# Split-precision float32r scoring: high/low operand pairs, paired row transposes and a separate bias matmul

A Trainium2 kernel in raw Bass, reviewed for correctness before it was run.

## The reference

~~~python
import numpy as np
import jax
import jax.numpy as jnp
def _softmax(x, axis=-1):
    return jax.nn.softmax(x, axis=axis)
def _gelu(x):
    return jax.nn.gelu(x, approximate=True)
def _silu(x):
    return jax.nn.silu(x)
def _sigmoid(x):
    return jax.nn.sigmoid(x)
def _layernorm(x, axis=-1, eps=1e-05):
    m = jnp.mean(x, axis=axis, keepdims=True)
    v = jnp.var(x, axis=axis, keepdims=True)
    return (x - m) / jnp.sqrt(v + eps)
def _scatter_add(tgt, idx, src, axis=0):
    return tgt.at[idx].add(src)
def _segment_sum(src, seg, n):
    return jax.ops.segment_sum(src, seg, n)
kernel_name = 'mk_rec_standalone_d1_rec_r8_748985'
def setup_inputs(seed: int=0):
    np.random.seed(seed)
    _w = jnp.asarray
    def _rec_inputs():
        import jax
        import jax.numpy as jnp
        _rk = jax.random.key(seed)
        r_movie_id = jax.random.randint(jax.random.fold_in(_rk, 1), (2048, 1), 145, 999883, jnp.int32)
        r_target_movie_id = jax.random.randint(jax.random.fold_in(_rk, 2), (2048, 1), 238, 999973, jnp.int32)
        return (r_movie_id, r_target_movie_id)
    r_movie_id, r_target_movie_id = _rec_inputs()
    def _L0_rec_setup():
        import jax, jax.numpy as jnp
        import numpy as np
        VOCAB = 125000
        EMBED = 64
        BATCH = 1024
        NUM_SAMPLED = 1024
        NEG_INF = -1000000000.0
        def _log_uniform_expected_count(ids, num_sampled, range_max):
            idsf = ids.astype(jnp.float32)
            p = (jnp.log(idsf + 2.0) - jnp.log(idsf + 1.0)) / jnp.log(float(range_max) + 1.0)
            return -jnp.expm1(num_sampled * jnp.log1p(-p))
        key = jax.random.key(seed)
        k1, k2, k3, k4, k5, k6 = jax.random.split(key, 6)
        movie_id = jax.random.randint(k1, (BATCH, 1), 0, VOCAB, dtype=jnp.int32)
        target_movie_id = jax.random.randint(k2, (BATCH, 1), 0, VOCAB, dtype=jnp.int32)
        sampled_ids = jax.random.randint(k3, (NUM_SAMPLED,), 0, VOCAB, dtype=jnp.int32)
        front_emb = jax.random.normal(k4, (VOCAB, EMBED), dtype=jnp.float32) * 0.05
        after_emb = jax.random.normal(k5, (VOCAB, EMBED), dtype=jnp.float32) * 0.05
        after_bias = jax.random.normal(k6, (VOCAB,), dtype=jnp.float32) * 0.05
        return {'movie_id': movie_id, 'target_movie_id': target_movie_id, 'sampled_ids': sampled_ids, 'front_emb': front_emb, 'after_emb': after_emb, 'after_bias': after_bias}
    _L0_rec_all = _L0_rec_setup()
    _L0_rec_in = {k: v for k, v in _L0_rec_all.items() if k in ('sampled_ids', 'front_emb', 'after_emb', 'after_bias')}
    del _L0_rec_all
    return {'r_movie_id': r_movie_id, 'r_target_movie_id': r_target_movie_id, 'L0_rec_sampled_ids': _L0_rec_in['sampled_ids'], 'L0_rec_front_emb': _L0_rec_in['front_emb'], 'L0_rec_after_emb': _L0_rec_in['after_emb'], 'L0_rec_after_bias': _L0_rec_in['after_bias']}
def reference(r_movie_id, r_target_movie_id, L0_rec_sampled_ids, L0_rec_front_emb, L0_rec_after_emb, L0_rec_after_bias):
    import jax
    import jax.numpy as jnp
    def _L0_rec_ref(movie_id, target_movie_id, sampled_ids, front_emb, after_emb, after_bias):
        import jax, jax.numpy as jnp
        import numpy as np
        VOCAB = 125000
        EMBED = 64
        BATCH = 1024
        NUM_SAMPLED = 1024
        NEG_INF = -1000000000.0
        def _log_uniform_expected_count(ids, num_sampled, range_max):
            idsf = ids.astype(jnp.float32)
            p = (jnp.log(idsf + 2.0) - jnp.log(idsf + 1.0)) / jnp.log(float(range_max) + 1.0)
            return -jnp.expm1(num_sampled * jnp.log1p(-p))
        inputs = front_emb[movie_id[:, 0]]
        labels = target_movie_id[:, 0]
        true_w = after_emb[labels]
        true_b = after_bias[labels]
        samp_w = after_emb[sampled_ids]
        samp_b = after_bias[sampled_ids]
        true_logits = jnp.sum(inputs * true_w, axis=-1) + true_b
        sampled_logits = jnp.einsum('bd,sd->bs', inputs, samp_w) + samp_b
        true_logits = true_logits - jnp.log(_log_uniform_expected_count(labels, NUM_SAMPLED, VOCAB))
        sampled_logits = sampled_logits - jnp.log(_log_uniform_expected_count(sampled_ids, NUM_SAMPLED, VOCAB))[None, :]
        hits = sampled_ids[None, :] == labels[:, None]
        sampled_logits = jnp.where(hits, sampled_logits + NEG_INF, sampled_logits)
        logits = jnp.concatenate([true_logits[:, None], sampled_logits], axis=1)
        loss = jax.nn.logsumexp(logits, axis=1) - logits[:, 0]
        return loss
    y = _L0_rec_ref(r_movie_id, r_target_movie_id, L0_rec_sampled_ids, L0_rec_front_emb, L0_rec_after_emb, L0_rec_after_bias)
    return y
_drawn_inputs = setup_inputs
def setup_inputs(seed=0):
    import zlib
    import numpy as np
    out = dict(_drawn_inputs(seed))
    spreads = {}
    factors = {'L0_rec_front_emb': 8.0, 'L0_rec_after_emb': 8.0, 'L0_rec_after_bias': 7.005}
    for name, (base, spread) in spreads.items():
        noise = np.random.default_rng([zlib.crc32(name.encode()), seed]).standard_normal(out[name].shape)
        drawn = base * np.exp(spread * noise) if base else spread * noise
        out[name] = jnp.asarray(drawn.astype(out[name].dtype))
    for name, factor in factors.items():
        out[name] = (out[name] * factor).astype(out[name].dtype)
    return out
~~~

## The kernel before

This version passed the check below.

~~~python
import math
import numpy as np
import concourse.bass as bass
from concourse import mybir
from concourse.alu_op_type import AluOpType as ALU
from contextlib import ExitStack
P = 128
VOCAB = 125000
EMBED = 64
AUG = EMBED + 1
SAMPLES = 1024
BATCH = 2048
SAMPLE_TILES = SAMPLES // P
TILES = BATCH // P
NEG_INF = -1e9
SLOTS = 4
GROUP = 4
BANK = 512
CORR = SAMPLE_TILES + TILES
SQRT_HALF = 0.70710677
LOG_P = (0.070376836, -0.1151461, 0.116769984)
LOG_Q = (-0.12420141, 0.14249323, -0.16668057)
LOG_R = (0.20000714, -0.24999994, 0.3333333)
LN2_LOW, LN2_HIGH = -0.00021219444, 0.6933594
def log_uniform_loss(nc, ids, sample_row, front, after, out):
    f32, i32 = mybir.dt.float32, mybir.dt.int32
    ACT = mybir.ActivationFunctionType
    AX = mybir.AxisListType
    ctx = ExitStack()
    with ctx:
        def sb(name, shape, dt=f32):
            return ctx.enter_context(nc.sbuf_tensor(name, shape, dt))
        def sem(name):
            return ctx.enter_context(nc.semaphore(name))
        LAB = SAMPLE_TILES
        MOV = SAMPLE_TILES + TILES
        COLS = MOV + TILES
        id_cols = sb("id_cols", [P, COLS], i32)
        wrap = sb("wrap", [P, COLS])
        wrapped = sb("wrapped", [P, COLS])
        rows = sb("rows", [P, COLS], i32)
        label = sb("label", [P, TILES])
        neg_label = sb("neg_label", [P, TILES])
        sample_ids = sb("sample_ids", [P, SAMPLES], i32)
        ident = sb("ident", [P, P])
        neg_inf = sb("neg_inf", [P, 1])
        ln_big = sb("ln_big", [P, 1])
        w_rows = sb("w_rows", [P, SAMPLE_TILES, AUG])
        x_rows = sb("x_rows", [P, TILES, AUG])
        t_rows = sb("t_rows", [P, TILES, AUG])
        wT = sb("wT", [AUG, SAMPLES])
        xT = sb("xT", [AUG, 2, P])
        masks = sb("masks", [P, TILES, SAMPLES])
        prod = sb("prod", [P, TILES, AUG])
        x12 = sb("x12", [P, 2 * CORR])
        expo = sb("expo", [P, 2 * CORR], i32)
        mant_i = sb("mant_i", [P, 2 * CORR], i32)
        small = sb("small", [P, 2 * CORR])
        expf = sb("expf", [P, 2 * CORR])
        mk = sb("mk", [P, 2 * CORR])
        r = sb("r", [P, 2 * CORR])
        r2 = sb("r2", [P, 2 * CORR])
        r3 = sb("r3", [P, 2 * CORR])
        pa = sb("pa", [P, 2 * CORR])
        pq = sb("pq", [P, 2 * CORR])
        pr = sb("pr", [P, 2 * CORR])
        half = sb("half", [P, 2 * CORR])
        logs = sb("logs", [P, 2 * CORR])
        diff = sb("diff", [P, CORR])
        tt = sb("tt", [P, CORR])
        ser = sb("ser", [P, CORR])
        et = sb("et", [P, CORR])
        quot = sb("quot", [P, CORR])
        sel = sb("sel", [P, CORR], i32)
        neg_id = sb("neg_id", [P, CORR])
        log_count = sb("log_count", [P, CORR])
        row_max = sb("row_max", [P, 2, TILES])
        neg_max = sb("neg_max", [P, TILES])
        sums = sb("sums", [P, TILES])
        dots = sb("dots", [P, TILES])
        top = sb("top", [P, TILES])
        shifted = sb("shifted", [P, 2, TILES])
        weights = sb("weights", [P, 2, TILES])
        total = sb("total", [P, TILES])
        log_total = sb("log_total", [P, TILES])
        loss = sb("loss", [P, TILES])
        logits = ctx.enter_context(nc.psum_tensor("logits", [P, SLOTS, SAMPLES], f32))
        ids_in = sem("ids_in")
        row_in = sem("row_in")
        rows_ok = sem("rows_ok")
        consts_ok = sem("consts_ok")
        ident_step = sem("ident_step")
        ident_ok = sem("ident_ok")
        labels_ok = sem("labels_ok")
        w_in = sem("w_in")
        x_in = [sem(f"x_in{k}") for k in range(GROUP)]
        t_in = [sem(f"t_in{k}") for k in range(GROUP)]
        step = sem("step")
        t_ready = sem("t_ready")
        et_ok = sem("et_ok")
        quot_ok = sem("quot_ok")
        log_count_ok = sem("log_count_ok")
        w_ok = sem("w_ok")
        w_turned = sem("w_turned")
        wT_ok = sem("wT_ok")
        x_turned = sem("x_turned")
        x_copied = sem("x_copied")
        logits_ok = sem("logits_ok")
        act_mask = sem("act_mask")
        act_square = sem("act_square")
        dve_mask = sem("dve_mask")
        max_ok = sem("max_ok")
        neg_ok = sem("neg_ok")
        exp_ok = sem("exp_ok")
        dot_ok = sem("dot_ok")
        shifted_ok = sem("shifted_ok")
        weights_ok = sem("weights_ok")
        total_ok = sem("total_ok")
        log_ok = sem("log_ok")
        loss_ok = sem("loss_ok")
        out_ok = sem("out_ok")
        on_act = lambda t: t % 4 < 2
        act_masks = [t for t in range(TILES) if on_act(t)]
        dve_masks = [t for t in range(TILES) if not on_act(t)]
        block = ctx.enter_context(nc.Block())
        @block.sync
        def _(sp):
            sp.dma_start(id_cols[:, :], ids).then_inc(ids_in, 16)
            sp.dma_start(sample_ids[:, :], sample_row.rearrange("(a n) -> a n", a=1).to_broadcast([P, SAMPLES])).then_inc(row_in, 16)
            sp.wait_ge(loss_ok, 1)
            sp.dma_start(out.rearrange("(p t) -> p t", t=TILES), loss[:, :]).then_inc(out_ok, 16)
            sp.wait_ge(out_ok, 16)
        @block.gpsimd
        def _(pool):
            pool.memset(ident[:, :], 0.0).then_inc(ident_step, 1)
            pool.memset(x_rows[:, :, EMBED], 1.0).then_inc(consts_ok, 1)
            pool.wait_ge(ident_step, 1)
            pool.affine_select(out=ident[:, :], in_=ident[:, :], compare_op=ALU.not_equal, fill=1.0,
                               base=0, pattern=[[-1, P]], channel_multiplier=1).then_inc(ident_ok, 1)
            def gather(dst, table, col):
                return pool.indirect_dma_start(dst, None, table,
                                               bass.IndirectOffsetOnAxis(ap=rows[:, col:col + 1], axis=0))
            pool.wait_ge(rows_ok, 1)
            for j in range(SAMPLE_TILES):
                gather(w_rows[:, j, :], after, j).then_inc(w_in, 16)
            for t in range(TILES):
                g, k = divmod(t, GROUP)
                if g:
                    pool.wait_ge(x_in[k], 16 * g)
                    pool.wait_ge(t_in[k], 16 * g)
                gather(x_rows[:, t, 0:EMBED], front, MOV + t).then_inc(x_in[k], 16)
                gather(t_rows[:, t, :], after, LAB + t).then_inc(t_in[k], 16)
        @block.tensor
        def _(pe):
            pe.wait_ge(ident_ok, 1)
            pe.wait_ge(consts_ok, 1)
            def turn_x(t):
                g, k = divmod(t, GROUP)
                pe.wait_ge(x_in[k], 16 * (g + 1))
                if t >= SLOTS:
                    pe.wait_ge(exp_ok, t - SLOTS + 1)
                nc.tensor.transpose(logits[0:AUG, t % SLOTS, 0:P], x_rows[:, t, :], ident[:, :]).then_inc(x_turned, 1)
            pe.wait_ge(w_ok, 1)
            for j in range(SAMPLE_TILES):
                m = nc.tensor.transpose(logits[0:AUG, SLOTS - 1, j * P:(j + 1) * P], w_rows[:, j, :], ident[:, :])
                if j % 4 == 3:
                    m.then_inc(w_turned, 1)
            turn_x(0)
            pe.wait_ge(wT_ok, 2)
            for t in range(TILES):
                if t + 1 < TILES:
                    turn_x(t + 1)
                pe.wait_ge(x_copied, t + 1)
                for h in range(2):
                    m = nc.tensor.matmul(logits[:, t % SLOTS, h * BANK:(h + 1) * BANK], xT[:, t % 2, :],
                                         wT[:, h * BANK:(h + 1) * BANK], start=True, stop=True)
                m.then_inc(logits_ok, 1)
        @block.scalar
        def _(act):
            nc.scalar.preload_act_table_set("natural_log_exp_and_others")
            made = [0]
            def square(t):
                nc.scalar.activation(masks[:, t, :], sample_ids[:, :], ACT.Square,
                                     bias=neg_label[:, t:t + 1], scale=1.0).then_inc(act_square, 1)
            def hit(t):
                made[0] += 1
                act.wait_ge(act_square, made[0])
                nc.scalar.activation(masks[:, t, :], masks[:, t, :], ACT.Exp, bias=ln_big[:, 0:1],
                                     scale=-256.0).then_inc(act_mask, 1)
            act.wait_ge(row_in, 16)
            act.wait_ge(labels_ok, 1)
            square(act_masks[0])
            square(act_masks[1])
            hit(act_masks[0])
            act.wait_ge(t_ready, 1)
            nc.scalar.activation(et[:, :], tt[:, :], ACT.Exp, scale=-1.0).then_inc(et_ok, 1)
            hit(act_masks[1])
            square(act_masks[2])
            act.wait_ge(quot_ok, 1)
            nc.scalar.activation(log_count[:, :], quot[:, :], ACT.Ln).then_inc(log_count_ok, 1)
            hit(act_masks[2])
            square(act_masks[3])
            hit(act_masks[3])
            todo = list(act_masks[4:])
            act.wait_ge(w_turned, 1)
            nc.scalar.copy(wT[:, 0:BANK], logits[0:AUG, SLOTS - 1, 0:BANK]).then_inc(wT_ok, 1)
            def copy_x(t):
                act.wait_ge(x_turned, t + 1)
                if t >= 2:
                    act.wait_ge(logits_ok, t - 1)
                nc.scalar.copy(xT[:, t % 2, :], logits[0:AUG, t % SLOTS, 0:P]).then_inc(x_copied, 1)
            copy_x(0)
            for t in range(TILES):
                if t + 1 < TILES:
                    copy_x(t + 1)
                act.wait_ge(max_ok, t + 1)
                nc.scalar.activation(logits[:, t % SLOTS, :], logits[:, t % SLOTS, :], ACT.Exp, bias=neg_max[:, t:t + 1],
                                     accum_out=sums[:, t:t + 1]).then_inc(exp_ok, 1)
                if todo:
                    if t % 2 == 0:
                        square(todo[0])
                    else:
                        hit(todo.pop(0))
            act.wait_ge(shifted_ok, 1)
            nc.scalar.activation(weights[:, :, :], shifted[:, :, :], ACT.Exp).then_inc(weights_ok, 1)
            act.wait_ge(total_ok, 1)
            nc.scalar.activation(log_total[:, :], total[:, :], ACT.Ln).then_inc(log_ok, 1)
        @block.vector
        def _(dve):
            done = [0]
            V = nc.vector
            def link(ins):
                done[0] += 1
                ins.then_inc(step, 1)
                dve.wait_ge(step, done[0])
            dve.wait_ge(ids_in, 16)
            link(V.tensor_scalar(wrap[:, :], id_cols[:, :], 0.0, float(VOCAB), ALU.is_lt, ALU.mult))
            link(V.scalar_tensor_tensor(wrapped[:, :], id_cols[:, :], float(VOCAB - 1), wrap[:, :], ALU.min, ALU.add))
            V.tensor_scalar(rows[:, :], wrapped[:, :], 0.0, None, ALU.max).then_inc(rows_ok, 1)
            V.memset(neg_inf[:, :], -NEG_INF)
            V.memset(ln_big[:, :], math.log(-NEG_INF))
            V.tensor_scalar(label[:, :], id_cols[:, LAB:MOV], 1.0, None, ALU.mult)
            link(V.tensor_scalar(neg_label[:, :], id_cols[:, LAB:MOV], -1.0, None, ALU.mult))
            V.tensor_scalar(neg_id[:, :], id_cols[:, 0:CORR], 0.0, 3e38, ALU.min, ALU.mult).then_inc(labels_ok, 1)
            V.tensor_scalar(x12[:, 0:CORR], id_cols[:, 0:CORR], 1.0, None, ALU.add)
            link(V.tensor_scalar(x12[:, CORR:], id_cols[:, 0:CORR], 2.0, None, ALU.add))
            bits = x12[:, :].bitcast(i32)
            V.tensor_scalar(expo[:, :], bits, 23, None, ALU.logical_shift_right)
            link(V.tensor_scalar(mant_i[:, :], bits, 0x7fffff, 0x3f000000, ALU.bitwise_and, ALU.bitwise_or))
            m = mant_i[:, :].bitcast(f32)
            V.tensor_scalar(small[:, :], m, SQRT_HALF, None, ALU.is_lt)
            link(V.scalar_tensor_tensor(mk[:, :], m, SQRT_HALF, m, ALU.is_lt, ALU.mult))
            V.scalar_tensor_tensor(expf[:, :], expo[:, :], 126.0, small[:, :], ALU.subtract, ALU.subtract)
            link(V.scalar_tensor_tensor(r[:, :], m, 1.0, mk[:, :], ALU.subtract, ALU.add))
            V.tensor_scalar(pa[:, :], r[:, :], LOG_P[0], LOG_P[1], ALU.mult, ALU.add)
            V.tensor_scalar(pq[:, :], r[:, :], LOG_Q[0], LOG_Q[1], ALU.mult, ALU.add)
            V.tensor_scalar(pr[:, :], r[:, :], LOG_R[0], LOG_R[1], ALU.mult, ALU.add)
            link(V.tensor_tensor(r2[:, :], r[:, :], r[:, :], ALU.mult))
            V.tensor_tensor(pa[:, :], pa[:, :], r[:, :], ALU.mult)
            V.tensor_tensor(pq[:, :], pq[:, :], r[:, :], ALU.mult)
            V.tensor_tensor(pr[:, :], pr[:, :], r[:, :], ALU.mult)
            V.scalar_tensor_tensor(half[:, :], r2[:, :], -0.5, r[:, :], ALU.mult, ALU.add)
            link(V.tensor_tensor(r3[:, :], r2[:, :], r[:, :], ALU.mult))
            link(V.scalar_tensor_tensor(pa[:, :], pa[:, :], LOG_P[2], r3[:, :], ALU.add, ALU.mult))
            link(V.scalar_tensor_tensor(pa[:, :], pq[:, :], LOG_Q[2], pa[:, :], ALU.add, ALU.add))
            link(V.tensor_tensor(pa[:, :], pa[:, :], r3[:, :], ALU.mult))
            link(V.scalar_tensor_tensor(pa[:, :], pr[:, :], LOG_R[2], pa[:, :], ALU.add, ALU.add))
            link(V.tensor_tensor(pa[:, :], pa[:, :], r3[:, :], ALU.mult))
            link(V.scalar_tensor_tensor(pa[:, :], expf[:, :], LN2_LOW, pa[:, :], ALU.mult, ALU.add))
            link(V.tensor_tensor(half[:, :], half[:, :], pa[:, :], ALU.add))
            link(V.scalar_tensor_tensor(logs[:, :], expf[:, :], LN2_HIGH, half[:, :], ALU.mult, ALU.add))
            link(V.tensor_tensor(diff[:, :], logs[:, CORR:], logs[:, 0:CORR], ALU.subtract))
            log_range = math.log(VOCAB + 1.0)
            c = [SAMPLES / (n * log_range ** n) for n in range(1, 7)]
            link(V.tensor_scalar(tt[:, :], diff[:, :], c[5], c[4], ALU.mult, ALU.add))
            link(V.tensor_tensor(tt[:, :], tt[:, :], diff[:, :], ALU.mult))
            for n in (3, 2, 1):
                link(V.scalar_tensor_tensor(tt[:, :], tt[:, :], c[n], diff[:, :], ALU.add, ALU.mult))
            link(V.scalar_tensor_tensor(tt[:, :], tt[:, :], c[0], diff[:, :], ALU.add, ALU.mult))
            e = [(-1.0) ** n / math.factorial(n + 1) for n in range(8)]
            V.tensor_scalar(sel[:, :], tt[:, :], 0.5, None, ALU.is_lt).then_inc(t_ready, 1)
            link(V.tensor_scalar(ser[:, :], tt[:, :], e[7], e[6], ALU.mult, ALU.add))
            link(V.tensor_tensor(ser[:, :], ser[:, :], tt[:, :], ALU.mult))
            for n in (5, 4, 3, 2, 1, 0):
                link(V.scalar_tensor_tensor(ser[:, :], ser[:, :], e[n], tt[:, :], ALU.add, ALU.mult))
            dve.wait_ge(et_ok, 1)
            link(V.tensor_scalar(quot[:, :], et[:, :], -1.0, 1.0, ALU.mult, ALU.add))
            link(V.copy_predicated(quot[:, :], sel[:, :], ser[:, :]))
            V.tensor_tensor(quot[:, :], quot[:, :], neg_id[:, :], ALU.add).then_inc(quot_ok, 1)
            todo = list(dve_masks)
            def make_mask():
                if todo:
                    t = todo.pop(0)
                    V.scalar_tensor_tensor(masks[:, t, :], sample_ids[:, :], label[:, t:t + 1],
                                           neg_inf[:, 0:1].to_broadcast([P, SAMPLES]), ALU.is_equal,
                                           ALU.mult).then_inc(dve_mask, 1)
            dve.wait_ge(row_in, 16)
            for _ in range(3):
                make_mask()
            dve.wait_ge(log_count_ok, 1)
            dve.wait_ge(w_in, 16 * SAMPLE_TILES)
            V.tensor_tensor(w_rows[:, :, EMBED], w_rows[:, :, EMBED], log_count[:, 0:SAMPLE_TILES],
                            ALU.subtract).then_inc(w_ok, 1)
            dve.wait_ge(w_turned, 2)
            V.tensor_copy(wT[:, BANK:], logits[0:AUG, SLOTS - 1, BANK:]).then_inc(wT_ok, 1)
            dve.wait_ge(consts_ok, 1)
            def top_logit(t):
                dve.wait_ge(logits_ok, t + 1)
                if on_act(t):
                    dve.wait_ge(act_mask, act_masks.index(t) + 1)
                else:
                    dve.wait_ge(dve_mask, dve_masks.index(t) + 1)
                V.tensor_tensor_reduce(out=logits[:, t % SLOTS, :], in0=logits[:, t % SLOTS, :], in1=masks[:, t, :],
                                       scale=1.0, scalar=-3e38, op0=ALU.subtract, op1=ALU.max,
                                       accum_out=row_max[:, 0, t:t + 1]).then_inc(neg_ok, 1)
            def negate(t):
                dve.wait_ge(neg_ok, t + 1)
                V.tensor_scalar(neg_max[:, t:t + 1], row_max[:, 0, t:t + 1], -1.0, None, ALU.mult).then_inc(max_ok, 1)
            def dot(t):
                g, k = divmod(t, GROUP)
                dve.wait_ge(x_in[k], 16 * (g + 1))
                dve.wait_ge(t_in[k], 16 * (g + 1))
                V.tensor_tensor_reduce(out=prod[:, t, :], in0=x_rows[:, t, :], in1=t_rows[:, t, :],
                                       scale=1.0, scalar=0.0, op0=ALU.mult, op1=ALU.add,
                                       accum_out=dots[:, t:t + 1]).then_inc(dot_ok, 1)
            for t in range(TILES):
                top_logit(t)
                negate(t)
                make_mask()
                if t >= 2:
                    if t > 2:
                        dve.wait_ge(dot_ok, t - 2)
                    dot(t - 2)
            for t in (TILES - 2, TILES - 1):
                dve.wait_ge(dot_ok, t)
                dot(t)
            dve.wait_ge(dot_ok, TILES)
            link(V.tensor_tensor(row_max[:, 1, :], dots[:, :], log_count[:, SAMPLE_TILES:], ALU.subtract))
            link(V.tensor_tensor(top[:, :], row_max[:, 0, :], row_max[:, 1, :], ALU.max))
            V.tensor_tensor(shifted[:, 0, :], row_max[:, 0, :], top[:, :], ALU.subtract)
            V.tensor_tensor(shifted[:, 1, :], row_max[:, 1, :], top[:, :], ALU.subtract).then_inc(shifted_ok, 1)
            dve.wait_ge(weights_ok, 1)
            dve.wait_ge(exp_ok, TILES)
            link(V.tensor_tensor(total[:, :], sums[:, :], weights[:, 0, :], ALU.mult))
            V.tensor_tensor(total[:, :], total[:, :], weights[:, 1, :], ALU.add).then_inc(total_ok, 1)
            dve.wait_ge(log_ok, 1)
            V.tensor_tensor(loss[:, :], log_total[:, :], shifted[:, 1, :], ALU.subtract).then_inc(loss_ok, 1)
def kernel(**inputs):
    import concourse.bacc as bacc
    from concourse.bass_utils import run_bass_kernel_spmd as run
    nc = bacc.Bacc("TRN2", target_bir_lowering=False, num_devices=1)
    got = {k: np.asarray(v) for k, v in inputs.items()}
    sampled = got["L0_rec_sampled_ids"]
    arrays = {
        "ids": np.concatenate([sampled.reshape(SAMPLE_TILES, P).T, got["r_target_movie_id"].reshape(P, TILES),
                               got["r_movie_id"].reshape(P, TILES)], axis=1),
        "sample_row": sampled,
        "front": got["L0_rec_front_emb"],
        "after": np.concatenate([got["L0_rec_after_emb"], got["L0_rec_after_bias"].reshape(VOCAB, 1)], axis=1),
    }
    arrays = {k: np.ascontiguousarray(a) for k, a in arrays.items()}
    args = [nc.dram_tensor(k, a.shape, mybir.dt.from_np(a.dtype), kind="ExternalInput").ap()
            for k, a in arrays.items()]
    out = nc.dram_tensor("out", (BATCH,), mybir.dt.float32, kind="ExternalOutput").ap()
    log_uniform_loss(nc, *args, out)
    return run(nc, [arrays], core_ids=[0]).results[0]["out"]
~~~

## The change

The change replaces the fp32 score matmuls by float32r ones and keeps fp32-like accuracy by splitting each operand into a rounded high part and a remainder. The high and low halves of x are stacked along the 128-row contraction and multiplied by doubled w_high and by doubled w_low, and a two-row matmul against ones adds the split bias. Sample rows are prepared in quarters, and batch tiles are transposed and copied in pairs. Splitting, transposing, PSUM evacuation and mask building then overlap across PE, ACT, DVE and the gather queue.

~~~diff
--- before.py
+++ after.py
@@ -13,8 +13,10 @@
 SAMPLE_TILES = SAMPLES // P
 TILES = BATCH // P
 NEG_INF = -1e9
 SLOTS = 4
+PAIR = 2
+QUARTERS = 4
 GROUP = 4
 BANK = 512
 CORR = SAMPLE_TILES + TILES
 SQRT_HALF = 0.70710677
@@ -47,10 +49,19 @@
         ln_big = sb("ln_big", [P, 1])
         w_rows = sb("w_rows", [P, SAMPLE_TILES, AUG])
         x_rows = sb("x_rows", [P, TILES, AUG])
         t_rows = sb("t_rows", [P, TILES, AUG])
-        wT = sb("wT", [AUG, SAMPLES])
-        xT = sb("xT", [AUG, 2, P])
+        f32r = mybir.dt.float32r
+        w_high = sb("w_high", [P, SAMPLE_TILES, 2, EMBED], f32r)
+        w_low = sb("w_low", [P, SAMPLE_TILES, 2, EMBED], f32r)
+        wT_high = sb("wT_high", [P, SAMPLES], f32r)
+        wT_low = sb("wT_low", [P, SAMPLES], f32r)
+        x_split = sb("x_split", [P, 2, PAIR, 2, EMBED], f32r)
+        xT = sb("xT", [P, 2, PAIR * P], f32r)
+        b_cols = sb("b_cols", [P, SAMPLE_TILES])
+        b_split = sb("b_split", [P, SAMPLE_TILES, 2], f32r)
+        b_parts = sb("b_parts", [2, SAMPLES], f32r)
+        ones = sb("ones", [2, P], f32r)
         masks = sb("masks", [P, TILES, SAMPLES])
         prod = sb("prod", [P, TILES, AUG])
         x12 = sb("x12", [P, 2 * CORR])
         expo = sb("expo", [P, 2 * CORR], i32)
@@ -91,21 +102,28 @@
         consts_ok = sem("consts_ok")
         ident_step = sem("ident_step")
         ident_ok = sem("ident_ok")
         labels_ok = sem("labels_ok")
-        w_in = sem("w_in")
-        x_in = [sem(f"x_in{k}") for k in range(GROUP)]
+        w_in = [sem(f"w_in{q}") for q in range(QUARTERS)]
+        x_in = [sem(f"x_in{k}") for k in range(2)]
         t_in = [sem(f"t_in{k}") for k in range(GROUP)]
         step = sem("step")
         t_ready = sem("t_ready")
         et_ok = sem("et_ok")
         quot_ok = sem("quot_ok")
         log_count_ok = sem("log_count_ok")
-        w_ok = sem("w_ok")
+        w_high_ok = sem("w_high_ok")
+        w_low_ok = sem("w_low_ok")
         w_turned = sem("w_turned")
-        wT_ok = sem("wT_ok")
+        wT_high_ok = sem("wT_high_ok")
+        wT_low_ok = sem("wT_low_ok")
+        b_split_ok = sem("b_split_ok")
+        b_turned = sem("b_turned")
+        b_parts_ok = sem("b_parts_ok")
+        x_high_ok = sem("x_high_ok")
+        x_low_ok = sem("x_low_ok")
         x_turned = sem("x_turned")
-        x_copied = sem("x_copied")
+        xT_ok = sem("xT_ok")
         logits_ok = sem("logits_ok")
         act_mask = sem("act_mask")
         act_square = sem("act_square")
         dve_mask = sem("dve_mask")
@@ -141,41 +159,69 @@
                 return pool.indirect_dma_start(dst, None, table,
                                                bass.IndirectOffsetOnAxis(ap=rows[:, col:col + 1], axis=0))
             pool.wait_ge(rows_ok, 1)
             for j in range(SAMPLE_TILES):
-                gather(w_rows[:, j, :], after, j).then_inc(w_in, 16)
-            for t in range(TILES):
+                gather(w_rows[:, j, :], after, j).then_inc(w_in[j // 2], 16)
+            def x_pair(u):
+                if u >= 2:
+                    pool.wait_ge(x_in[u % 2], 32 * (u // 2))
+                for t in (2 * u, 2 * u + 1):
+                    gather(x_rows[:, t, 0:EMBED], front, MOV + t).then_inc(x_in[u % 2], 16)
+            def true_row(t):
                 g, k = divmod(t, GROUP)
                 if g:
-                    pool.wait_ge(x_in[k], 16 * g)
                     pool.wait_ge(t_in[k], 16 * g)
-                gather(x_rows[:, t, 0:EMBED], front, MOV + t).then_inc(x_in[k], 16)
                 gather(t_rows[:, t, :], after, LAB + t).then_inc(t_in[k], 16)
+            x_pair(0)
+            for u in range(1, TILES // 2):
+                x_pair(u)
+                true_row(u - 1)
+            for t in range(TILES // 2 - 1, TILES):
+                true_row(t)
         @block.tensor
         def _(pe):
             pe.wait_ge(ident_ok, 1)
             pe.wait_ge(consts_ok, 1)
-            def turn_x(t):
-                g, k = divmod(t, GROUP)
-                pe.wait_ge(x_in[k], 16 * (g + 1))
-                if t >= SLOTS:
-                    pe.wait_ge(exp_ok, t - SLOTS + 1)
-                nc.tensor.transpose(logits[0:AUG, t % SLOTS, 0:P], x_rows[:, t, :], ident[:, :]).then_inc(x_turned, 1)
-            pe.wait_ge(w_ok, 1)
+            def turn_x(u):
+                pe.wait_ge(x_low_ok, u + 1)
+                if u >= 2:
+                    pe.wait_ge(exp_ok, 2 * u - 3)
+                for i in range(PAIR):
+                    m = nc.tensor.transpose(logits[:, 2 * u % SLOTS, i * P:(i + 1) * P],
+                                            x_split[:, u % 2, i].rearrange("p a d -> p (a d)").bitcast(f32), ident[:, :])
+                m.then_inc(x_turned, 1)
+            for q in range(QUARTERS):
+                pe.wait_ge(w_low_ok, q + 1)
+                for src, slot in ((w_high, 3), (w_low, 2)):
+                    for j in (2 * q, 2 * q + 1):
+                        m = nc.tensor.transpose(logits[:, slot, j * P:(j + 1) * P],
+                                                src[:, j].rearrange("p a d -> p (a d)").bitcast(f32), ident[:, :])
+                m.then_inc(w_turned, 1)
+            turn_x(0)
+            pe.wait_ge(b_split_ok, 1)
             for j in range(SAMPLE_TILES):
-                m = nc.tensor.transpose(logits[0:AUG, SLOTS - 1, j * P:(j + 1) * P], w_rows[:, j, :], ident[:, :])
-                if j % 4 == 3:
-                    m.then_inc(w_turned, 1)
-            turn_x(0)
-            pe.wait_ge(wT_ok, 2)
-            for t in range(TILES):
-                if t + 1 < TILES:
-                    turn_x(t + 1)
-                pe.wait_ge(x_copied, t + 1)
+                m = nc.tensor.transpose(logits[0:2, 1, j * P:(j + 1) * P], b_split[:, j, :].bitcast(f32), ident[:, :])
+            m.then_inc(b_turned, 1)
+            def score(t):
                 for h in range(2):
-                    m = nc.tensor.matmul(logits[:, t % SLOTS, h * BANK:(h + 1) * BANK], xT[:, t % 2, :],
-                                         wT[:, h * BANK:(h + 1) * BANK], start=True, stop=True)
+                    bank = slice(h * BANK, (h + 1) * BANK)
+                    o = logits[:, t % SLOTS, bank]
+                    x = xT[:, t // 2 % 2, t % 2 * P:(t % 2 + 1) * P]
+                    nc.tensor.matmul(o, x, wT_high[:, bank], start=True, stop=False)
+                    nc.tensor.matmul(o, x, wT_low[:, bank], start=False, stop=False)
+                    m = nc.tensor.matmul(o, ones[:, :], b_parts[:, bank], start=False, stop=True)
                 m.then_inc(logits_ok, 1)
+            pe.wait_ge(wT_high_ok, QUARTERS)
+            pe.wait_ge(wT_low_ok, QUARTERS)
+            pe.wait_ge(b_parts_ok, 2)
+            for u in range(TILES // 2):
+                pe.wait_ge(xT_ok, u + 1)
+                score(2 * u)
+                if u + 1 < TILES // 2:
+                    turn_x(u + 1)
+                if u >= 2:
+                    pe.wait_ge(exp_ok, 2 * u - 2)
+                score(2 * u + 1)
         @block.scalar
         def _(act):
             nc.scalar.preload_act_table_set("natural_log_exp_and_others")
             made = [0]
@@ -188,35 +234,58 @@
                 nc.scalar.activation(masks[:, t, :], masks[:, t, :], ACT.Exp, bias=ln_big[:, 0:1],
                                      scale=-256.0).then_inc(act_mask, 1)
             act.wait_ge(row_in, 16)
             act.wait_ge(labels_ok, 1)
+            def raise_w(q):
+                act.wait_ge(w_in[q], 32)
+                j = slice(2 * q, 2 * q + 2)
+                nc.scalar.copy(w_high[:, j], w_rows[:, j, 0:EMBED].rearrange("p j (a d) -> p j a d", a=1)
+                               .to_broadcast([P, 2, 2, EMBED])).then_inc(w_high_ok, 1)
+            def copy_w(q):
+                act.wait_ge(w_turned, q + 1)
+                c = slice(2 * q * P, (2 * q + 2) * P)
+                nc.scalar.copy(wT_high[:, c], logits[:, 3, c]).then_inc(wT_high_ok, 1)
+            def raise_x(u):
+                act.wait_ge(x_in[u % 2], 32 * (u // 2 + 1))
+                if u >= 2:
+                    act.wait_ge(x_turned, u - 1)
+                nc.scalar.copy(x_split[:, u % 2, :, 0, :], x_rows[:, 2 * u:2 * u + 2, 0:EMBED]).then_inc(x_high_ok, 1)
+            def copy_x(u):
+                act.wait_ge(x_turned, u + 1)
+                if u >= 2:
+                    act.wait_ge(logits_ok, 2 * u - 2)
+                nc.scalar.copy(xT[:, u % 2, :], logits[:, 2 * u % SLOTS, 0:PAIR * P]).then_inc(xT_ok, 1)
             square(act_masks[0])
-            square(act_masks[1])
             hit(act_masks[0])
             act.wait_ge(t_ready, 1)
             nc.scalar.activation(et[:, :], tt[:, :], ACT.Exp, scale=-1.0).then_inc(et_ok, 1)
-            hit(act_masks[1])
-            square(act_masks[2])
+            square(act_masks[1])
+            raise_w(0)
             act.wait_ge(quot_ok, 1)
             nc.scalar.activation(log_count[:, :], quot[:, :], ACT.Ln).then_inc(log_count_ok, 1)
+            hit(act_masks[1])
+            raise_w(1)
+            copy_w(0)
+            square(act_masks[2])
+            copy_w(1)
+            raise_w(2)
             hit(act_masks[2])
-            square(act_masks[3])
-            hit(act_masks[3])
-            todo = list(act_masks[4:])
-            act.wait_ge(w_turned, 1)
-            nc.scalar.copy(wT[:, 0:BANK], logits[0:AUG, SLOTS - 1, 0:BANK]).then_inc(wT_ok, 1)
-            def copy_x(t):
-                act.wait_ge(x_turned, t + 1)
-                if t >= 2:
-                    act.wait_ge(logits_ok, t - 1)
-                nc.scalar.copy(xT[:, t % 2, :], logits[0:AUG, t % SLOTS, 0:P]).then_inc(x_copied, 1)
+            copy_w(2)
+            todo = list(act_masks[3:])
+            raise_w(3)
+            copy_w(3)
+            raise_x(0)
             copy_x(0)
+            act.wait_ge(b_turned, 1)
+            nc.scalar.copy(b_parts[:, 0:BANK], logits[0:2, 1, 0:BANK]).then_inc(b_parts_ok, 1)
             for t in range(TILES):
-                if t + 1 < TILES:
-                    copy_x(t + 1)
+                if t % 2 == 0 and t + 2 < TILES:
+                    raise_x(t // 2 + 1)
                 act.wait_ge(max_ok, t + 1)
                 nc.scalar.activation(logits[:, t % SLOTS, :], logits[:, t % SLOTS, :], ACT.Exp, bias=neg_max[:, t:t + 1],
                                      accum_out=sums[:, t:t + 1]).then_inc(exp_ok, 1)
+                if t % 2 == 0 and t + 2 < TILES:
+                    copy_x(t // 2 + 1)
                 if todo:
                     if t % 2 == 0:
                         square(todo[0])
                     else:
@@ -293,17 +362,44 @@
                     t = todo.pop(0)
                     V.scalar_tensor_tensor(masks[:, t, :], sample_ids[:, :], label[:, t:t + 1],
                                            neg_inf[:, 0:1].to_broadcast([P, SAMPLES]), ALU.is_equal,
                                            ALU.mult).then_inc(dve_mask, 1)
+            V.memset(ones[:, :].bitcast(f32), 1.0)
             dve.wait_ge(row_in, 16)
-            for _ in range(3):
-                make_mask()
+            def lower_w(q):
+                dve.wait_ge(w_high_ok, q + 1)
+                for a in range(2):
+                    j = slice(2 * q, 2 * q + 2)
+                    m = V.tensor_tensor(w_low[:, j, a], w_rows[:, j, 0:EMBED], w_high[:, j, a].bitcast(f32), ALU.subtract)
+                m.then_inc(w_low_ok, 1)
+            def copy_w(q):
+                dve.wait_ge(w_turned, q + 1)
+                c = slice(2 * q * P, (2 * q + 2) * P)
+                V.tensor_copy(wT_low[:, c], logits[:, 2, c]).then_inc(wT_low_ok, 1)
+            def lower_x(u):
+                dve.wait_ge(x_high_ok, u + 1)
+                V.tensor_tensor(x_split[:, u % 2, :, 1, :], x_rows[:, 2 * u:2 * u + 2, 0:EMBED],
+                                x_split[:, u % 2, :, 0, :].bitcast(f32), ALU.subtract).then_inc(x_low_ok, 1)
+            make_mask()
+            lower_w(0)
+            copy_w(0)
+            make_mask()
+            lower_w(1)
+            copy_w(1)
+            make_mask()
+            lower_w(2)
+            copy_w(2)
+            make_mask()
+            lower_w(3)
             dve.wait_ge(log_count_ok, 1)
-            dve.wait_ge(w_in, 16 * SAMPLE_TILES)
-            V.tensor_tensor(w_rows[:, :, EMBED], w_rows[:, :, EMBED], log_count[:, 0:SAMPLE_TILES],
-                            ALU.subtract).then_inc(w_ok, 1)
-            dve.wait_ge(w_turned, 2)
-            V.tensor_copy(wT[:, BANK:], logits[0:AUG, SLOTS - 1, BANK:]).then_inc(wT_ok, 1)
+            dve.wait_ge(w_in[3], 32)
+            link(V.tensor_tensor(b_cols[:, :], w_rows[:, :, EMBED], log_count[:, 0:SAMPLE_TILES], ALU.subtract))
+            link(V.tensor_copy(b_split[:, :, 0], b_cols[:, :]))
+            V.tensor_tensor(b_split[:, :, 1], b_cols[:, :], b_split[:, :, 0].bitcast(f32), ALU.subtract).then_inc(b_split_ok, 1)
+            copy_w(3)
+            lower_x(0)
+            dve.wait_ge(b_turned, 1)
+            V.tensor_copy(b_parts[:, BANK:], logits[0:2, 1, BANK:]).then_inc(b_parts_ok, 1)
             dve.wait_ge(consts_ok, 1)
             def top_logit(t):
                 dve.wait_ge(logits_ok, t + 1)
                 if on_act(t):
@@ -317,23 +413,24 @@
                 dve.wait_ge(neg_ok, t + 1)
                 V.tensor_scalar(neg_max[:, t:t + 1], row_max[:, 0, t:t + 1], -1.0, None, ALU.mult).then_inc(max_ok, 1)
             def dot(t):
                 g, k = divmod(t, GROUP)
-                dve.wait_ge(x_in[k], 16 * (g + 1))
+                dve.wait_ge(x_in[t // 2 % 2], 32 * (t // 4 + 1))
                 dve.wait_ge(t_in[k], 16 * (g + 1))
                 V.tensor_tensor_reduce(out=prod[:, t, :], in0=x_rows[:, t, :], in1=t_rows[:, t, :],
                                        scale=1.0, scalar=0.0, op0=ALU.mult, op1=ALU.add,
                                        accum_out=dots[:, t:t + 1]).then_inc(dot_ok, 1)
+            dots_done = 0
             for t in range(TILES):
                 top_logit(t)
                 negate(t)
+                if t % 2 == 0 and t + 2 < TILES:
+                    lower_x(t // 2 + 1)
                 make_mask()
-                if t >= 2:
-                    if t > 2:
-                        dve.wait_ge(dot_ok, t - 2)
-                    dot(t - 2)
-            for t in (TILES - 2, TILES - 1):
-                dve.wait_ge(dot_ok, t)
+                if t >= 2 and t % 2:
+                    dot(dots_done)
+                    dots_done += 1
+            for t in range(dots_done, TILES):
                 dot(t)
             dve.wait_ge(dot_ok, TILES)
             link(V.tensor_tensor(row_max[:, 1, :], dots[:, :], log_count[:, SAMPLE_TILES:], ALU.subtract))
             link(V.tensor_tensor(top[:, :], row_max[:, 0, :], row_max[:, 1, :], ALU.max))
~~~

## The check

The check is the build for the chip, then a run in the instruction-level simulator with its race detector on. The run must end, and the outputs must be finite and agree with the reference within bounds. The ways it can end:

A. it passes
B. a data race: two accesses to the same memory (SBUF, PSUM or DRAM) that nothing orders, a PSUM bank conflict among them
C. a semaphore race: a wait that different increments can meet, or an increment or clear that is not ordered with a wait and can change what the wait sees
D. deadlock or hang: instructions wait on each other for ever, whether the build finds the cycle, the simulator stops, or the run times out
E. NaN or inf turns up in an output or on the way
F. wrong values: finite, but they differ from the reference by more than the check allows
G. a read of memory that was never written or still holds another tile's data, or an access out of bounds
H. the build refuses the kernel: no space, an operand or instruction that the hardware rules do not allow, or a check of the builder such as low-precision accumulation
I. the chip stops the program with an error

## The review, before the run

**Gathers.** Each `w_in[j // 2]` gets 2×16 and is awaited at 32. `x_pair(u)` waits `32 * (u // 2)` before it reuses a semaphore, so `raise_x` and `dot` thresholds of 32, 64, … are unambiguous. `true_row` covers 0..6 and then 7..15. Safe.

**Main-loop PSUM.** `logits` fills all eight banks, two per slot.
- `turn_x(u)` writes slot 2u%4 after `exp_ok >= 2u-3`, which is exp(2u-4) on the same slot.
- `score(2u)` waits `xT_ok` u+1, so the copy out of that slot is done.
- `score(2u+1)` waits `exp_ok >= 2u-2`, which is exp(2u-3) on the same slot.
- First use of slots 1, 2 and 3 follows `b_parts_ok` 2, `wT_low_ok` 4 and `wT_high_ok` 4. Safe.

**Double buffers.** `copy_x(u)` overwrites `xT[u%2]` after `logits_ok >= 2u-2`, so both scores of pair u-2 are done. `raise_x(u)` waits `x_turned >= u-1`, and `lower_x` inherits that through `x_high_ok`. Safe.

**Progress.** ACT runs `raise_x(u+1)` before exp(2u) and `copy_x(u+1)` after it. DVE runs `lower_x(u+1)` after `negate(2u)`, and PE turns after `score(2u)`. No cycle appears. The setup chain resolves, and `raise_x`, `lower_x` and `copy_x` all reach u=7.

**Masks.** ACT builds three before the loop; tile 5 is ready at t=1, then 8, 9, 12 and 13 at t=3, 5, 7 and 9. DVE starts with four. All arrive before `top_logit` needs them.

**Removed dot waits.** Each `dot` writes its own `prod` and `dots` columns, and the final wait is `dot_ok` 16. Safe.

**Numerics and initialisation.** The two wide products give (xh+xl)(wh+wl), and the two-row matmul adds bh+bl. Each group covers exactly one bank, with `start=True` only on its first matmul. Every PSUM range that is read has been written. SBUF use fits easily.

**Build.** `ones` is filled through `.bitcast(f32)` but read as float32r. A builder rule on how float32r operands are produced could object. The four-dimensional broadcast in `raise_w` is a smaller doubt.

**Least trusted: the weight quarters in PSUM.** The old code signalled at `j % 4 == 3`, a bank edge, so PE never wrote the bank being evacuated. A quarter is now 256 fp32 columns, half of a 512-column bank. In slot 3, quarters 0 and 1 share one bank and quarters 2 and 3 share the next.

- Slot 2 (DVE): `copy_w(0)` precedes `lower_w(1)` in DVE order. PE's quarter 1 waits `w_low_ok` 2, so it is ordered. Quarter 3 is ordered the same way.
- Slot 3, quarter 3 (ACT): `copy_w(2)` precedes `raise_w(3)`, which leads to `w_high_ok` 4, `w_low_ok` 4 and then PE. Ordered.
- Slot 3, quarter 1 (ACT): the order is `raise_w(1)` and then `copy_w(0)`. PE needs only `pe.wait_ge(w_low_ok, q + 1)` = 2, which reaches back to `raise_w(1)` and not to the copy after it. `copy_w(0)` signals only `wT_high_ok`, which PE awaits after all the transposes.

So PE's transposes into `logits[:, 3, 256:512]` and ACT's read of `logits[:, 3, 0:256]` share a bank and all four quadrants, with nothing ordering them. The columns are disjoint, but the Trainium skill's PSUM page says a PE write and a ScalarE access to one bank and quadrant collide even at different addresses, and that guarding must be by bank.

In likely timing the DVE mask between `copy_w(0)` and `lower_w(1)` keeps them about a microsecond apart. A detector that goes by overlap in time or by bytes would stay quiet. One that goes by order and bank reports it. Running `copy_w(0)` before `raise_w(1)` would close the gap.

Chances: A 30%, B 51%, C 2%, D 2%, E 1%, F 4%, G 1%, H 8%, I 1%.

Forecast: B

## The result

The version failed with a data race.

~~~text
PsumBankConflict: PSUM bank conflict (core 0): PE WRITE(logits) and the earlier Activation READ(logits) both use PSUM bank 6, partitions 0-31, and nothing orders them: the earlier instruction is Activation instruction #9 and engine PE is only synchronized with Activation instructions through #8. Two engines may not access one 2048-byte PSUM bank within the same 32-partition quadrant at the same time, reads included and whether or not their bytes overlap (here partitions 0-127 on Activation and 0-127 on PE): the bank is one single-ported RAM per partition and the hardware does not arbitrate. On trn2 the NEFF runs to completion and NRT reports TRAINIUM_NC_ERROR_TYPE_PSUM_COLLISION (NRT_EXEC_COMPLETED_WITH_ERR, code 1004), a colliding read can return corrupted data and a colliding Activation or DVE write is mostly dropped; measured for every pairing of a PE write, an Activation read or write and a DVE read or write in one block, clean across quadrants and across banks. Order the two with a semaphore wait, or put them on different banks. (neuron-cc's scheduler fences such pairs, in a pass concourse does not run; Tile serializes the accesses to each PSUM bank.)
Prior Instruction I-400 : ACT TensorCopy wait:S[w_turned]>=1 out=[dt.float32r@wT_high_set:[[1024, 128], [1, 256]]] in=[dt.float32@logits_set+3072:[[4096, 128], [1, 256]]]  update:S[wT_high_ok]++1
Current Instruction I-214 :  PE Matmult wait:S[w_low_ok]>=2 out=[dt.float32@logits_set+3328:[[4096, 128], [1, 128]]] in=[dt.float32@ident_set:[[128, 128], [1, 128]], dt.float32@w_high_set+256:[[1024, 128], [1, 128]]] start_tensor_calc=True stop_tensor_calc=True is_transpose=True tile_size=(128, 128) tile_position=(0, 0) 
~~~

## The repair

A later version passed the same check. Against the failing version:

~~~diff
--- before.py
+++ after.py
@@ -183,6 +183,9 @@
             pe.wait_ge(consts_ok, 1)
             def turn_x(u):
                 pe.wait_ge(x_low_ok, u + 1)
+                if u == 0:
+                    pe.wait_ge(wT_high_ok, 1)
+                    pe.wait_ge(wT_low_ok, 1)
                 if u >= 2:
                     pe.wait_ge(exp_ok, 2 * u - 3)
                 for i in range(PAIR):
@@ -191,13 +194,15 @@
                 m.then_inc(x_turned, 1)
             for q in range(QUARTERS):
                 pe.wait_ge(w_low_ok, q + 1)
-                for src, slot in ((w_high, 3), (w_low, 2)):
-                    for j in (2 * q, 2 * q + 1):
-                        m = nc.tensor.transpose(logits[:, slot, j * P:(j + 1) * P],
-                                                src[:, j].rearrange("p a d -> p (a d)").bitcast(f32), ident[:, :])
+                for part, src in enumerate((w_high, w_low)):
+                    for i in range(2):
+                        m = nc.tensor.transpose(logits[:, q, part * BANK + i * P:part * BANK + (i + 1) * P],
+                                                src[:, 2 * q + i].rearrange("p a d -> p (a d)").bitcast(f32), ident[:, :])
                 m.then_inc(w_turned, 1)
             turn_x(0)
             pe.wait_ge(b_split_ok, 1)
+            pe.wait_ge(wT_high_ok, 2)
+            pe.wait_ge(wT_low_ok, 2)
             for j in range(SAMPLE_TILES):
                 m = nc.tensor.transpose(logits[0:2, 1, j * P:(j + 1) * P], b_split[:, j, :].bitcast(f32), ident[:, :])
             m.then_inc(b_turned, 1)
@@ -243,7 +248,7 @@
             def copy_w(q):
                 act.wait_ge(w_turned, q + 1)
                 c = slice(2 * q * P, (2 * q + 2) * P)
-                nc.scalar.copy(wT_high[:, c], logits[:, 3, c]).then_inc(wT_high_ok, 1)
+                nc.scalar.copy(wT_high[:, c], logits[:, q, 0:2 * P]).then_inc(wT_high_ok, 1)
             def raise_x(u):
                 act.wait_ge(x_in[u % 2], 32 * (u // 2 + 1))
                 if u >= 2:
@@ -374,7 +379,7 @@
             def copy_w(q):
                 dve.wait_ge(w_turned, q + 1)
                 c = slice(2 * q * P, (2 * q + 2) * P)
-                V.tensor_copy(wT_low[:, c], logits[:, 2, c]).then_inc(wT_low_ok, 1)
+                V.tensor_copy(wT_low[:, c], logits[:, q, BANK:BANK + 2 * P]).then_inc(wT_low_ok, 1)
             def lower_x(u):
                 dve.wait_ge(x_high_ok, u + 1)
                 V.tensor_tensor(x_split[:, u % 2, :, 1, :], x_rows[:, 2 * u:2 * u + 2, 0:EMBED],
~~~

## Which parts matter

Each of these was run through the same check:

- the repair without its part at lines 186 to 186 (from `if u >= 2:`) of the failing version: passed the check
- the repair without its part at lines 201 to 201 (from `for j in range(SAMPLE_TILES):`) of the failing version: passed the check
- only the part of the repair at lines 194 to 197 (from `for src, slot in ((w_high, 3), (w_low, 2)):`) of the failing version: read memory that it had not written, or went out of bounds ("RuntimeError: Attempt to read data for psum tensor logits (id: 1) accessed memory that's uninitialized")
- only the part of the repair at lines 246 to 246 (from `nc.scalar.copy(wT_high[:, c], logits[:, 3, c]).then_inc(wT_high_ok, 1)`) of the failing version: read memory that it had not written, or went out of bounds ("RuntimeError: Attempt to read data for psum tensor logits (id: 1) accessed memory that's uninitialized")
- only the part of the repair at lines 377 to 377 (from `V.tensor_copy(wT_low[:, c], logits[:, 2, c]).then_inc(wT_low_ok, 1)`) of the failing version: read memory that it had not written, or went out of bounds ("RuntimeError: Attempt to read data for psum tensor logits (id: 1) accessed memory that's uninitialized")
- the repair without its part at lines 194 to 197 (from `for src, slot in ((w_high, 3), (w_low, 2)):`) of the failing version: read memory that it had not written, or went out of bounds ("RuntimeError: Attempt to read data for psum tensor logits (id: 1) accessed memory that's uninitialized")

## Why

**The fault.** Weight quarters are 256 columns wide, and a PSUM bank holds 512 fp32 columns. The failing loop `for src, slot in ((w_high, 3), (w_low, 2)):` therefore puts the high halves of quarters 0 and 1 into one bank. Slot 3 starts at element 3 × 1024 = 3072 of the partition, which is byte 12288 and bank 6.

ACT evacuates quarter 0 with `nc.scalar.copy(wT_high[:, c], logits[:, 3, c])`, which at q = 0 reads elements 3072 to 3327. PE's quarter 1 begins with j = 2, at 3072 + 256 = 3328. The message shows both addresses: `logits_set+3072` for the read and `logits_set+3328` for the write. The columns are disjoint, but bank and partitions are the same.

**Why nothing orders them.** ACT's code order is `raise_w(1)` and then `copy_w(0)`. The first increments `w_high_ok` to 2. That releases `lower_w(1)` on DVE, whose second subtraction increments `w_low_ok` to 2, and that satisfies PE's `pe.wait_ge(w_low_ok, q + 1)` at q = 1.

This chain ends at `raise_w(1)`. `copy_w(0)` raises only `wT_high_ok`, which PE first awaits after all setup transposes.

Counting ACT's instructions from the first `square` as #1 makes `raise_w(1)` #8 and `copy_w(0)` #9. That matches "only synchronized with Activation instructions through #8".

By reading, this is the only such pair among the weight quarters:
- In slot 3, `copy_w(2)` precedes `raise_w(3)` on ACT.
- In slot 2, DVE runs `copy_w(0)` before `lower_w(1)` and `copy_w(2)` before `lower_w(3)`.

**The repair.** Three edits change the layout together. PE now writes `logits[:, q, part * BANK + i * P:part * BANK + (i + 1) * P]`. ACT reads `logits[:, q, 0:2 * P]` and DVE reads `logits[:, q, BANK:BANK + 2 * P]`.

Quarter q thus owns banks 2q and 2q + 1, so PE filling the next quarter never touches the bank that ACT or DVE is draining. This is a cure: the shared bank is gone.

The three edits depend on each other. Each of them alone, and the repair without the PE edit, read uninitialised PSUM, because writer and reader then name different places.

**The added waits.** The new layout makes turn_x(0) reuse bank 0 and the bias transposes reuse banks 2 and 3. The repair adds waits on `wT_high_ok` and `wT_low_ok` before each.

Leaving out either pair still passed. The code shows why: turn_x(0) already waits for `x_low_ok`. `raise_x(0)` follows every `copy_w` on ACT, and `lower_x(0)` follows every `copy_w` on DVE. The bias transposes come after turn_x(0) on PE. Neither pair touches the reported conflict.

**Not settled.** The three layout edits with both pairs of waits removed were not run. Nor was the smaller change of placing `copy_w(0)` before `raise_w(1)` on ACT, which by reading also orders the pair.

## On a chip

It could do harm on a chip: the Trainium skill's PSUM page records that a TensorE write and a ScalarE read of one bank and quadrant at the same time raise `PSUM_COLLISION`, and that the colliding read mostly returns wrong data, here in `wT_high`. Whether the two overlap in a given run depends on timing, which nothing shown measures.

## The review in hindsight

The forecast was right. The step that decided it compared the quarter width with the bank width and then followed `w_low_ok` = 2 back to "`raise_w(1)` and not to the copy after it". The tool's message states the same gap as #8 against #9. The review also cleared slot 2 and quarter 3 of slot 3 for reasons that the code bears out.

One estimate leaves out its condition. The review says that "In likely timing the DVE mask between `copy_w(0)` and `lower_w(1)` keeps them about a microsecond apart". That holds if `raise_w(1)` has ended before DVE reaches the mask. ACT may be held at `act.wait_ge(w_in[q], 32)` inside `raise_w(1)` while DVE finishes its own copy and the mask. Then the end of `raise_w(1)` releases `lower_w(1)` and ACT's `copy_w(0)` together, and only the two subtractions stand between the start of the read and PE's write. The order of `raise_w(1)` and `copy_w(0)` on ACT shows this without a run.

That comfort, and the doubt whether the detector goes by time or bytes, are the grounds the review gives for a quiet detector. The message goes by order and by bank.

## What to carry to other kernels

When a staging step is cut into smaller pieces, compare the piece with the 512-column fp32 PSUM bank: two pieces that share a bank and a 32-partition quadrant need an order between the drain of the first and the fill of the second, even though their columns differ. Follow the filler's wait back, through any engine in between, to the exact instruction of the draining engine that it rests on; work that the draining engine issues after that instruction is not covered by that wait. Giving each piece its own bank removes that pair, but writer and readers must move together, two engines that drain one bank in the same 32-partition quadrant still need an order between them, and each later reuse of those banks must be checked for an order that already exists.
